# A change to a kernel

A Trainium2 kernel in raw Bass. Each change is traced through the code before it is run; then its result is given, and at the end why.

## The inputs

The reference program's inputs, by name, type and shape:

~~~text
L0_attn_x: float32 [1, 2048, 128]
L0_attn_kernel: float32 [3, 16, 128, 64]
L0_attn_WO: float32 [1, 1024, 128]
L0_ffn_W1: float32 [512, 128]
L0_ffn_b1: float32 [512]
L0_ffn_W2: float32 [128, 512]
L0_ffn_b2: float32 [128]
L1_attn_qkv_w: float32 [3072, 128]
L1_attn_out_w: float32 [128, 1024]
L1_attn_bias_p: float32 [16, 1, 1]
L1_attn_bias_a: float32 [16, 1, 1]
L1_attn_rope_freqs: float32 [32]
L1_ffn_Wr: float32 [128, 8]
L1_ffn_br: float32 [8]
L1_ffn_ln_g: float32 [128]
L1_ffn_ln_b: float32 [128]
L1_ffn_W1: float32 [8, 128, 512]
L1_ffn_b1: float32 [8, 512]
L1_ffn_W2: float32 [8, 512, 128]
L1_ffn_b2: float32 [8, 128]
~~~

## The kernel

This version passes the check below. Parts that the changes do not touch are left out, as marked.

~~~python
import concourse.bass as bass
from concourse import mybir
from contextlib import ExitStack
F32 = mybir.dt.float32
F16 = mybir.dt.float16
BF16 = mybir.dt.bfloat16
ALU = mybir.AluOpType
ACT = mybir.ActivationFunctionType
AX = mybir.AxisListType
P = 128
D = 128
S = 2048
H = 16
DH = 64
NT = S // P
QC = 512
NC = S // QC
NCH = H * NC
NS = NT // 2
FF = 512
FT = FF // P
NE = 8
LN_EPS = 1e-05
PEAK_MIN = 1e-15
MAXROW = P
RING = 6
LAG = 2
ROUND = 12582912.0
LINE = 2 * S
# ... lines 30 to 36 stand in the diff
    def sb(self, name, shape, dt=F32):
        return self.ctx.enter_context(self.nc.sbuf_tensor(name, shape, dt))
    def ps(self, name, shape, dt=F32):
        return self.ctx.enter_context(self.nc.psum_tensor(name, shape, dt))
    def sem(self, name):
        return self.ctx.enter_context(self.nc.semaphore(name))
def flat(ap):
    return ap.rearrange("p a b -> p (a b)")
def constants_stage(nc, k, x):
    with ExitStack() as ctx:
        m = Memory(nc, ctx)
        zeroed, made, loaded = m.sem("c_zeroed"), m.sem("c_made"), m.sem("c_loaded")
        block = ctx.enter_context(nc.Block())
        @block.sync
        def _(sp):
            sp.dma_start(k.x[:, :, :], x.rearrange("a (t p) m -> p (a t) m", p=P)).then_inc(loaded, 16)
            sp.wait_ge(loaded, 16)
        @block.gpsimd
        def _(pool):
            nc.gpsimd.memset(k.ident[:, :], 0.0).then_inc(zeroed, 1)
            nc.gpsimd.memset(k.ones[:, :], 1.0)
            pool.wait_ge(zeroed, 1)
            nc.gpsimd.affine_select(out=k.ident[:, :], in_=k.ident[:, :], compare_op=ALU.not_equal, fill=1.0,
                                    base=0, pattern=[[-1, P]], channel_multiplier=1).then_inc(made, 1)
            pool.wait_ge(made, 1)
            nc.gpsimd.tensor_copy(k.ident16[:, :], k.ident[:, :])
def layernorm_stage(nc, k, tag, src, dst, dstT, affine=None):
    with ExitStack() as ctx:
        m = Memory(nc, ctx)
        stats, mv = m.sb(tag + "stats", [P, NT, 6]), m.sb(tag + "mv", [P, NT, 2])
        std, rstd = m.sb(tag + "std", [P, NT]), m.sb(tag + "rstd", [P, NT])
        tp = m.ps(tag + "tp", [P, 4, 4, P])
        stats_done, mv_done, var_done = m.sem(tag + "stats_done"), m.sem(tag + "mv_done"), m.sem(tag + "var_done")
        std_done, rstd_done, tile_done = m.sem(tag + "std_done"), m.sem(tag + "rstd_done"), m.sem(tag + "tile_done")
        turned, copied, scaled = m.sem(tag + "turned"), m.sem(tag + "copied"), m.sem(tag + "scaled")
        block = ctx.enter_context(nc.Block())
        @block.vector
        def _(ve):
            for t in range(NT):
                nc.vector.bn_stats(stats[:, t, :], src[:, t, :]).then_inc(stats_done, 1)
            for t in range(NT):
                ve.wait_ge(stats_done, t + 1)
                nc.vector.bn_aggr(mv[:, t, :], stats[:, t, :]).then_inc(mv_done, 1)
            ve.wait_ge(mv_done, NT)
            nc.vector.tensor_scalar(std[:, :], mv[:, :, 1], LN_EPS, None, ALU.add).then_inc(var_done, 1)
            ve.wait_ge(std_done, 1)
            nc.vector.reciprocal(rstd[:, :], std[:, :]).then_inc(rstd_done, 1)
            ve.wait_ge(rstd_done, 1)
            if affine is not None:
                ve.wait_ge(affine[2], 32)
            for t in range(NT):
                ins = nc.vector.tensor_scalar(dst[:, t, :], src[:, t, :], mv[:, t, 0:1], rstd[:, t:t + 1],
                                              ALU.subtract, ALU.mult)
                if affine is None:
                    ins.then_inc(tile_done, 1)
                else:
                    gain, shift, _ = affine
                    ins.then_inc(scaled, 1)
                    ve.wait_ge(scaled, 2 * t + 1)
                    nc.vector.tensor_tensor(dst[:, t, :], dst[:, t, :], gain, ALU.mult).then_inc(scaled, 1)
                    ve.wait_ge(scaled, 2 * t + 2)
                    nc.vector.tensor_tensor(dst[:, t, :], dst[:, t, :], shift, ALU.add).then_inc(tile_done, 1)
        @block.tensor
        def _(pe):
            for t in range(NT):
                pe.wait_ge(tile_done, t + 1)
                nc.tensor.transpose(tp[:, t // 4, t % 4, :], dst[:, t, :], k.ident[:, :]).then_inc(turned, 1)
        @block.scalar
        def _(act):
            act.wait_ge(var_done, 1)
            nc.scalar.activation(std[:, :], std[:, :], ACT.Sqrt).then_inc(std_done, 1)
            for g in range(4):
                act.wait_ge(turned, 4 * g + 4)
                nc.scalar.activation(dstT[:, 4 * g * P:4 * (g + 1) * P], flat(tp[:, g, :, :]), ACT.Copy)\
                   .then_inc(copied, 1)
def ternary_ffn_stage(nc, k, W1, b1, W2, b2, gate):
    with ExitStack() as ctx:
        m = Memory(nc, ctx)
        w = m.sb("tf_w", [P, 2, FF])
        mag = m.sb("tf_mag", [P, 2, FF])
        part, scale = m.sb("tf_part", [P, 2]), m.sb("tf_scale", [P, 2])
# ... lines 118 to 123 left out
        loaded, mags, summed, scaled = m.sem("tf_loaded"), m.sem("tf_mags"), m.sem("tf_summed"), m.sem("tf_scaled")
        chain, turned, copied = m.sem("tf_chain"), m.sem("tf_turned"), m.sem("tf_copied")
        up, act_done, down, gated = m.sem("tf_up"), m.sem("tf_act"), m.sem("tf_down"), m.sem("tf_gated")
# ... lines 127 to 136 left out
        def _(act):
# ... lines 138 to 140 left out
            for i in range(2):
                act.wait_ge(turned, i + 1)
                nc.scalar.activation(wT[:, i, :], ps[:, 1 + i, :], ACT.Copy).then_inc(copied, 1)
            for j in range(FT):
                for c in range(NC):
                    n = NC * j + c
                    act.wait_ge(up, n + 1)
                    nc.scalar.activation(hT[:, j, c * QC:(c + 1) * QC], ps[:, n % 4, :], ACT.Gelu,
                                         bias=bias1[:, j:j + 1]).then_inc(act_done, 1)
            for g in range(NT // 4):
                act.wait_ge(down, g + 1)
                nc.scalar.activation(flat(gate[:, 4 * g:4 * g + 4, :]), ps[:, 4 + g, :], ACT.Silu).then_inc(gated, 1)
        @block.vector
        def _(ve):
# ... lines 155 to 161 left out
            for i in range(2):
                link(nc.vector.reduce_sum(part[:, i:i + 1], mag[:, i, :], AX.X))
            ve.wait_ge(summed, 1)
            link(nc.vector.tensor_scalar(scale[:, :], ps[:, 0, 0:2], 1.0 / (FF * D), 1e-08, ALU.mult, ALU.max))
            link(nc.vector.tensor_scalar(above[:, :], scale[:, :], 0.5, None, ALU.mult))
            link(nc.vector.tensor_scalar(below[:, :], scale[:, :], -0.5, None, ALU.mult))
            for i in range(2):
# ... lines 169 to 172 left out
                nc.vector.tensor_tensor(t[:, i, :], t[:, i, :], w[:, i, :], ALU.add).then_inc(scaled, 1)
        @block.tensor
        def _(pe):
            pe.wait_ge(chain, 2)
            nc.tensor.matmul(ps[:, 0, 0:2], k.ones[:, 0:P], part[:, :], start=True, stop=True).then_inc(summed, 1)
            for i in range(2):
                pe.wait_ge(scaled, i + 1)
                for j in range(FT):
                    last = nc.tensor.transpose(ps[:, 1 + i, j * P:(j + 1) * P], t[:, i, j * P:(j + 1) * P],
                                               k.ident[:, :])
                last.then_inc(turned, 1)
            pe.wait_ge(copied, 2)
            for j in range(FT):
                for c in range(NC):
                    n = NC * j + c
                    if n >= 4:
                        pe.wait_ge(act_done, n - 3)
                    nc.tensor.matmul(ps[:, n % 4, :], wT[:, 0, j * P:(j + 1) * P], k.xnT[:, c * QC:(c + 1) * QC],
                                     start=True, stop=True).then_inc(up, 1)
            pe.wait_ge(act_done, FT * NC)
            for q in range(NT):
# ... lines 194 to 197 left out
                last = nc.tensor.matmul(o, k.ones[0:1, 0:P], bias2[:, :], start=False, stop=True)
                if q % 4 == 3:
                    last.then_inc(down, 1)
# ... lines 201 to 205 left out
def start_weight_loads(nc, k, w, W, Wo, loaded):
    with nc.Block() as block:
        @block.sync
        def _(sp):
# ... lines 210 to 212 left out
            for half in range(2):
                sp.dma_start(k.wo[half * DH:(half + 1) * DH, :, :],
                             Wo[0].rearrange("(d h) m -> d h m", h=H)).then_inc(loaded, 16)
def turn_weights_stage(nc, k, w, Wqkv, Wo):
    with ExitStack() as ctx:
# ... lines 218 to 222 left out
        loaded, loaded_o, turned, copied = m.sem("tw_loaded"), m.sem("tw_loaded_o"), m.sem("tw_turned"), m.sem("tw_copied")
# ... lines 224 to 231 left out
        def _(pe):
            pe.wait_ge(loaded, 16)
            for g in range(NG):
# ... lines 235 to 238 left out
                for q in range(4):
                    t = 4 * g + q
                    src = raw[:, t, :] if t < NW else out2[:, t - NW, :, :].rearrange("p a d -> p (a d)")
                    last = nc.tensor.transpose(ps[:, g % 8, q, :], src, k.ident[:, :])
                last.then_inc(turned, 1)
        @block.scalar
        def _(act):
            for g in range(NG):
# ... lines 247 to 251 left out
                else:
                    dst = flat(k.wo[:, n - NW:n - NW + 4, :])
                nc.scalar.activation(dst, flat(ps[:, g % 8, :, :]), ACT.Copy).then_inc(copied, 1)
# ... lines 255 to 257 left out
def rope_stage(nc, k, table, freqs):
    with ExitStack() as ctx:
# ... lines 260 to 263 left out
        loaded, counted, chain, reduced, done_ = (m.sem("rp_loaded"), m.sem("rp_counted"), m.sem("rp_chain"),
                                                  m.sem("rp_reduced"), m.sem("rp_done"))
# ... lines 266 to 275 left out
        def _(ve):
# ... lines 277 to 286 left out
            for i in range(2):
                quarter = 0.25 if i == 0 else 0.0
                r = table[:, i, :]
                link(nc.vector.tensor_scalar(turns[:, :], ang[:, :], 0.15915494309189535, quarter, ALU.mult, ALU.add))
                link(nc.vector.tensor_scalar(turns[:, :], turns[:, :], ROUND, ROUND, ALU.add, ALU.subtract))
                for j, part in enumerate(TWO_PI_PARTS):
                    link(nc.vector.scalar_tensor_tensor(r, turns[:, :], -part, ang[:, :] if j == 0 else r,
                                                        ALU.mult, ALU.add))
                if i == 0:
                    link(nc.vector.tensor_scalar(r, r, HALF_PI, None, ALU.add))
# ... lines 297 to 302 left out
def bias_stage(nc, k, bias_p, bias_a):
    with ExitStack() as ctx:
# ... lines 305 to 308 left out
        loaded, counted, chain, ready = m.sem("bs_loaded"), m.sem("bs_counted"), m.sem("bs_chain"), m.sem("bs_ready")
        logged, biased, stored = m.sem("bs_logged"), m.sem("bs_biased"), m.sem("bs_stored")
# ... lines 311 to 324 left out
        def _(ve):
# ... lines 326 to 331 left out
            link(nc.vector.reciprocal(unit[:, :], k.sscale[0:H, :]))
# ... lines 333 to 341 left out
        def _(act):
# ... lines 343 to 345 left out
            nc.scalar.activation(dist[:, :], dist[:, :], ACT.Ln, scale=a[:, 0:1], bias=k.ones[0:H, 0:1])\
               .then_inc(logged, 1)
def qkv_stage(nc, k, layer, w, softmax_scale, rope=None, weights=None):
    rotate = rope is not None
    with ExitStack() as ctx:
        m = Memory(nc, ctx)
        g = f"q{layer}_"
# ... lines 353 to 357 left out
        NB = 4
# ... lines 359 to 362 left out
        chain, turned, peaked = m.sem(g + "chain"), m.sem(g + "turned"), m.sem(g + "peaked")
        job, high, low, stored = m.sem(g + "job"), m.sem(g + "high"), m.sem(g + "low"), [m.sem(g + "stored0"), m.sem(g + "stored1")]
        wready, scaled = m.sem(g + "wready"), m.sem(g + "scaled")
        prod, rot = m.sem(g + "prod"), m.sem(g + "rot")
# ... lines 367 to 380 left out
        def _(ve):
# ... lines 382 to 397 left out
            link(nc.vector.reciprocal(inv[:, :], bc[:, :]))
# ... lines 399 to 408 left out
            nc.vector.tensor_scalar(flat(k.wo[:, :, :]), flat(k.wo[:, :, :]), bc[:, 2:3], None, ALU.mult)
# ... lines 410 to 431 left out
                    if j == len(pairs) - 1:
                        rotated_low(j)
                    continue
                n = NV + j
                b = (j // 2) % 2
                if j // 2 >= 2:
                    ve.wait_ge(stored[b], 32 * (j // 4))
                ve.wait_ge(high, n + 1)
                sl = slice(half * 1024, (half + 1) * 1024)
                nc.vector.tensor_tensor(ol[:, b, sl], ps[:, n % NB, :], oh[:, b, sl], ALU.subtract).then_inc(low, 1)
        @block.scalar
        def _(act):
            for n in range(NV):
                act.wait_ge(job, n + 1)
                nc.scalar.activation(k.va[:, n, 0:512], ps[:, n % NB, 0:512], ACT.Copy).then_inc(high, 1)
            for j, (pr, i, half) in enumerate(pairs):
                n = NV + j
                b = (j // 2) % 2
                if j // 2 >= 2:
                    act.wait_ge(stored[b], 32 * (j // 4))
                if rotate:
                    act.wait_ge(rot, j + 1)
                    src = t1[:, j % 2, :]
                else:
                    act.wait_ge(job, n + 1)
                    src = ps[:, n % NB, :]
                nc.scalar.activation(oh[:, b, half * 1024:(half + 1) * 1024], src, ACT.Copy).then_inc(high, 1)
        if rotate:
            @block.gpsimd
            def _(pool):
                for j in range(len(pairs)):
                    pool.wait_ge(prod, 2 * j + 2)
                    nc.gpsimd.tensor_tensor(t1[:, j % 2, :], t1[:, j % 2, :], t2[:, j % 2, :], ALU.add)\
                      .then_inc(rot, 1)
        @block.tensor
        def _(pe):
            pe.wait_ge(scaled, 1)
            nc.tensor.transpose(ps[0:3, 0, 0:P], bc[:, :], k.ident[:, :]).then_inc(turned, 1)
            pe.wait_ge(scaled, 2)
            nc.tensor.matmul(ps[:, 1, 0:3], k.ones[0:3, 0:P], diag[:, :], start=True, stop=True).then_inc(peaked, 1)
            pe.wait_ge(wready, 1)
            for n in range(NV):
                if n >= NB:
                    pe.wait_ge(low, n - NB + 1)
                    pe.wait_ge(high, n - NB + 1)
                for c in range(2):
                    last = nc.tensor.matmul(ps[:, n % NB, c * 512:(c + 1) * 512], k.xnT[:, n * P:(n + 1) * P],
                                            w[:, 2, c * 512:(c + 1) * 512], start=True, stop=True)
                last.then_inc(job, 1)
            pe.wait_ge(wready, 5 if rotate else 3)
            for j, (pr, i, half) in enumerate(pairs):
                if rotate:
                    if j == 0:
                        pe.wait_ge(low, NV)
                        pe.wait_ge(high, NV)
                    if j >= 2:
                        pe.wait_ge(prod, 2 * (j - 1))
                    for c in range(2):
                        q0 = half * 1024 + c * 512
                        for u, mat in enumerate((w, wsw)):
                            last = nc.tensor.matmul(ps[:, 2 * (j % 2) + u, c * 512:(c + 1) * 512],
                                                    mat[:, i, pr * P:(pr + 1) * P], k.xnT[:, q0:q0 + 512],
                                                    start=True, stop=True)
                    last.then_inc(job, 1)
                    continue
                n = NV + j
                pe.wait_ge(low, n - NB + 1)
                pe.wait_ge(high, n - NB + 1)
                for c in range(2):
                    q0 = half * 1024 + c * 512
                    last = nc.tensor.matmul(ps[:, n % NB, c * 512:(c + 1) * 512], w[:, i, pr * P:(pr + 1) * P],
                                            k.xnT[:, q0:q0 + 512], start=True, stop=True)
                last.then_inc(job, 1)
def attention_stage(nc, k, layer, bias=False):
    with ExitStack() as ctx:
        m = Memory(nc, ctx)
        g = f"a{layer}_"
        qh, ql = m.sb(g + "qh", [P, 2 * S], F16), m.sb(g + "ql", [P, 2 * S], F16)
        kh, kl = m.sb(g + "kh", [P, 2 * S], F16), m.sb(g + "kl", [P, 2 * S], F16)
        lower = m.sb(g + "lower", [P, P], F16)
# ... lines 512 to 518 stand in the diff
        st = m.ps(g + "st", [P, 2, 2 * QC])
        jb = m.ps(g + "jb", [P, 2 * QC])
        ov = m.ps(g + "ov", [P, QC])
        xb = m.ps(g + "xb", [P, QC])
# ... lines 523 to 528 stand in the diff
        row_ready, row_done = m.sem(g + "row_ready"), m.sem(g + "row_done")
# ... lines 530 to 536 stand in the diff
        block = ctx.enter_context(nc.Block())
        def summed_by(step):
            n, s = divmod(step, NS)
            return pool_adds * n + min(max(1, s), pool_adds)
        @block.sync
        def _(sp):
            for h in range(H):
                if h >= 1:
                    sp.wait_ge(loaded, 16 * loads * h)
                if h >= 2:
                    sp.wait_ge(st_read, NS * NC * (h - 1))
                at = slice((h % 2) * S, (h % 2 + 1) * S)
                pr, half = h // 2, slice((h % 2) * DH, (h % 2 + 1) * DH)
                for low in (slice(0, DH), slice(DH, P)):
                    sp.dma_start(qh[low, at], k.qk_high[0, pr][half, :]).then_inc(loaded, 16)
                    sp.dma_start(kh[low, at], k.qk_high[1, pr][half, :]).then_inc(loaded, 16)
                    sp.dma_start(ql[low, at], k.qk_low[0, pr][half, :]).then_inc(loaded, 16)
                    sp.dma_start(kl[low, at], k.qk_low[1, pr][half, :]).then_inc(loaded, 16)
                if bias:
                    sp.dma_start(tab[:, h % 2, :], k.bias_rows(h)).then_inc(loaded, 16)
        @block.tensor
        def _(pe):
            def maxima(n, j):
                if j == 0 and n % NC == 0:
                    pe.wait_ge(loaded, 16 * loads * (n // NC + 1))
                if NJ * n + j >= 1:
                    pe.wait_ge(max_done, NJ * n + j)
                base = (n // NC % 2) * S
                q0 = base + (n % NC) * QC + (j // 2) * P
                k0 = base + (j % 2) * 2 * QC
                nc.tensor.matmul(jb[:, 0:QC], qh[0:DH, q0:q0 + P], kh[0:DH, k0:k0 + QC], start=True, stop=True)
                nc.tensor.matmul(jb[:, QC:2 * QC], qh[DH:P, q0:q0 + P], kh[DH:P, k0 + QC:k0 + 2 * QC],
# ... lines 569 to 576 stand in the diff
                last.then_inc(row_ready, 1)
            def scores(n, s):
                step = NS * n + s
                base = (n // NC % 2) * S
                q0 = base + (n % NC) * QC
                if s == 0:
                    pe.wait_ge(row_done, n + 1)
                if step >= 2:
                    pe.wait_ge(st_read, step - 1)
                for r, (keys, queries) in enumerate(((kh, qh), (kh, ql), (kl, qh), (lower, rows))):
                    for t in range(2):
                        half = slice(t * DH, (t + 1) * DH)
                        k0 = base + (2 * s + t) * P
                        w = lower[half, :] if r == 3 else keys[half, k0:k0 + P]
                        x = rows[half, n % 2, :] if r == 3 else queries[half, q0:q0 + QC]
                        last = nc.tensor.matmul(st[:, step % 2, t * QC:(t + 1) * QC], w, x,
                                                start=(r == 0), stop=(r == 3))
                last.then_inc(st_ready, 1)
            def values(n, s):
                step = NS * n + s
                pe.wait_ge(exp_done, step + 1)
                if s == 0 and n >= 1:
                    pe.wait_ge(ov_saved, n)
                h = n // NC
                for t in range(2):
                    last = nc.tensor.matmul(ov[t * DH:(t + 1) * DH, :], k.va[:, 2 * s + t, h * DH:(h + 1) * DH],
# ... lines 603 to 626 stand in the diff
                maxima(0, j)
            row(0)
            for j in range(NJ):
                maxima(1, j)
            def ahead(n, s):
# ... lines 632 to 641 stand in the diff
                for s in range(NS):
                    step = NS * n + s
                    if bias:
                        if step + 1 < NCH * NS:
                            scores(*divmod(step + 1, NS))
                        ahead(n, s)
                        between(n, s)
                    elif s % 2 == 0:
                        ahead(n, s)
                        scores(n, s)
                        scores(n, s + 1)
                        ahead(n, s + 1)
                        between(n, s + 1)
                    if s % 2 == 0 and step >= LAG:
                        values(*divmod(step - LAG, NS))
# ... lines 657 to 664 stand in the diff
                act.wait_ge(merged, n + 1)
                if n >= 1:
                    act.wait_ge(row_ready, n)
                nc.scalar.activation(m4w[:, :, 0:DH + 1:DH], m4[:, :].unsqueeze(2).broadcast_to([P, 4, 2]), ACT.Copy,
                                     scale=1.0 / MAXROW).then_inc(m4_done, 1)
            def row(n):
                act.wait_ge(row_ready, n + 1)
                nc.scalar.activation(rows[:, n % 2, :], xb[:, :], ACT.Copy).then_inc(row_done, 1)
            def exponent(n, s):
                step = NS * n + s
                r = step % RING
                if bias:
                    act.wait_ge(added, step + 1)
                    nc.scalar.activation(prob[:, r, :], prob[:, r, :], ACT.Exp, scale=k.sscale[:, 0:1])\
                       .then_inc(exp_done, 1)
                else:
                    act.wait_ge(st_ready, step + 1)
                    if step >= RING:
                        act.wait_ge(pv_done, step - RING + 1)
                        act.wait_ge(summed, summed_by(step - RING))
                    nc.scalar.activation(prob[:, r, :], st[:, step % 2, :], ACT.Exp, scale=k.sscale[:, 0:1])\
                       .then_inc(exp_done, 1)
# ... lines 687 to 694 stand in the diff
            for n in range(NCH):
                for s in range(NS):
# ... lines 697 to 707 stand in the diff
                ve.wait_ge(max_ready, NJ * n + j + 1)
                if bias:
                    c0 = 2 * QC + (n % NC) * QC + (j // 2) * P - (j % 2) * 2 * QC
                    nc.vector.tensor_tensor_reduce(
                        out=junk[:, :], in0=jb[:, :], in1=tab[:, n // NC % 2, c0:c0 + 2 * QC][:, ::-1], scale=1.0,
                        scalar=-3.0e38, op0=ALU.add, op1=ALU.max, accum_out=mx[:, j // 2, j % 2:j % 2 + 1])\
                      .then_inc(max_done, 1)
                else:
                    nc.vector.reduce_max(mx[:, j // 2, j % 2:j % 2 + 1], jb[:, :], AX.X).then_inc(max_done, 1)
            def merge(n):
                ve.wait_ge(max_done, NJ * n + NJ)
                if n >= 1:
                    ve.wait_ge(m4_done, n)
                nc.vector.tensor_reduce(m4[:, :], mx[:, :, :], AX.X, ALU.max).then_inc(merged, 1)
                ve.wait_ge(merged, n + 1)
            def add_bias(n, s):
                step = NS * n + s
                ve.wait_ge(st_ready, step + 1)
                if step >= RING:
                    ve.wait_ge(pv_done, step - RING + 1)
                    ve.wait_ge(summed, summed_by(step - RING))
                c0 = S - QC + 2 * s * P - (n % NC) * QC
                first = tab[:, n // NC % 2, c0:c0 + QC]
                window = bass.AP(first.tensor, first.offset, [first.ap[0], [P, 2], [1, QC]])
# ... lines 732 to 745 stand in the diff
            for j in range(NJ):
                maxima(0, j)
            merge(0)
            for j in range(NJ):
                maxima(1, j)
            for n in range(NCH):
                if n + 1 < NCH:
                    merge(n + 1)
                for s in range(NS):
                    if bias:
# ... lines 756 to 767 stand in the diff
            for piece in pieces:
                nc.gpsimd.memset(piece, 0.0).then_inc(zeroed, 1)
# ... lines 770 to 779 stand in the diff
                    first = prob[:, (step - 1) % RING, :] if s == 1 else t
                    if s >= 2:
                        pool.wait_ge(summed, pool_adds * n + s - 1)
# ... lines 783 to 788 stand in the diff
        prod, summed, stored = m.sem(f"m{layer}_prod"), m.sem(f"m{layer}_sum"), m.sem(f"m{layer}_stored")
        block = ctx.enter_context(nc.Block())
        @block.vector
        def _(ve):
            for t in range(NT):
                nc.vector.tensor_tensor(k.acc[:, t, :], k.acc[:, t, :], gate[:, t, :], ALU.mult).then_inc(prod, 1)
            for t in range(NT):
                ve.wait_ge(prod, t + 1)
                nc.vector.tensor_tensor(k.x[:, t, :], k.x[:, t, :], k.acc[:, t, :], ALU.add).then_inc(summed, 1)
        if out is not None:
            @block.sync
            def _(sp):
                o = out.rearrange("a (t p) m -> p (a t) m", p=P)
                for q in range(4):
                    sp.wait_ge(summed, 4 * q + 4)
                    sp.dma_start(o[:, 4 * q:4 * q + 4, :], k.x[:, 4 * q:4 * q + 4, :]).then_inc(stored, 16)
                sp.wait_ge(stored, 64)
def experts_stage(nc, k, t):
    with ExitStack() as outer:
        mo = Memory(nc, outer)
        nT = mo.sb("ex_nT", [D, S])
        onehot = mo.sb("ex_onehot", [P, NT, NE])
        oneT, oneT16 = mo.sb("ex_oneT", [NE, S]), mo.sb("ex_oneT16", [NE, S], F16)
        prob = mo.sb("ex_prob", [P, NT])
        w1, w2 = mo.sb("ex_w1", [D, NE, FF]), mo.sb("ex_w2", [P, FT, NE, D])
        gain, shift = mo.sb("ex_gain", [P, D]), mo.sb("ex_shift", [P, D])
        affine_loaded, weights_loaded = mo.sem("ex_affine_loaded"), mo.sem("ex_weights_loaded")
        def start_loads(sp):
            sp.dma_start(gain[:, :], t["L1_ffn_ln_g"].partition_broadcast(P)).then_inc(affine_loaded, 16)
            sp.dma_start(shift[:, :], t["L1_ffn_ln_b"].partition_broadcast(P)).then_inc(affine_loaded, 16)
            sp.dma_start(w1[:, :, :], t["L1_ffn_W1"].rearrange("e m f -> m e f")).then_inc(weights_loaded, 16)
            for j in range(FT):
                sp.dma_start(w2[:, j, :, :], t["L1_ffn_W2"][:, j * P:(j + 1) * P, :].rearrange("e f d -> f e d"))\
                  .then_inc(weights_loaded, 16)
        router_stage(nc, k, t, onehot, oneT, oneT16, prob, start_loads)
        layernorm_stage(nc, k, "n2_", k.xn, k.acc, nT, affine=(gain[:, :], shift[:, :], affine_loaded))
        expert_products_stage(nc, k, t, nT, onehot, oneT, oneT16, prob, w1, w2, weights_loaded)
def router_stage(nc, k, t, onehot, oneT, oneT16, prob, start_loads):
    with ExitStack() as ctx:
        m = Memory(nc, ctx)
        wr, br = m.sb("rt_w", [D, NE]), m.sb("rt_b", [1, NE])
        logit, rank = m.sb("rt_logit", [P, NT, NE]), m.sb("rt_rank", [P, NT, NE])
        ranki = m.sb("rt_ranki", [P, NT, NE], mybir.dt.int32)
        e, top = m.sb("rt_e", [P, NT, NE]), m.sb("rt_top", [P, NT])
        ps = m.ps("rt_ps", [P, NT, NE])
        tp = m.ps("rt_tp", [NE, 4, 512])
        loaded, made, counted, chain = m.sem("rt_loaded"), m.sem("rt_made"), m.sem("rt_counted"), m.sem("rt_chain")
        shifted, exped, chosen, turned, copied = (m.sem("rt_shifted"), m.sem("rt_exped"), m.sem("rt_chosen"),
                                                  m.sem("rt_turned"), m.sem("rt_copied"))
        block = ctx.enter_context(nc.Block())
        @block.sync
        def _(sp):
            sp.dma_start(wr[:, :], t["L1_ffn_Wr"]).then_inc(loaded, 16)
            sp.dma_start(br[:, :], t["L1_ffn_br"].rearrange("(a e) -> a e", a=1)).then_inc(loaded, 16)
            start_loads(sp)
        @block.gpsimd
        def _(pool):
            nc.gpsimd.iota(ranki[:, :, :], pattern=[[0, NT], [-1, NE]], base=NE, channel_multiplier=0)\
              .then_inc(counted, 1)
        @block.tensor
        def _(pe):
            pe.wait_ge(loaded, 32)
            for q in range(NT):
                nc.tensor.matmul(ps[:, q, :], k.xnT[:, q * P:(q + 1) * P], wr[:, :], start=(q == 0), stop=False,
                                 skip_group_check=True)
                last = nc.tensor.matmul(ps[:, q, :], k.ones[0:1, 0:P], br[:, :], start=False, stop=True,
                                        skip_group_check=True)
            last.then_inc(made, 1)
            pe.wait_ge(chosen, 1)
            for q in range(NT):
                last = nc.tensor.transpose(tp[:, q // 4, (q % 4) * P:(q % 4 + 1) * P], onehot[:, q, :], k.ident[:, :])
            last.then_inc(turned, 1)
        @block.vector
        def _(ve):
            done = 0
            def link(ins):
                nonlocal done
                done += 1
                ins.then_inc(chain, 1)
                ve.wait_ge(chain, done)
# ... lines 869 to 881 left out
            link(nc.vector.tensor_reduce(prob[:, :], e[:, :, :], AX.X, ALU.add))
            link(nc.vector.reciprocal(prob[:, :], prob[:, :]))
        @block.scalar
        def _(act):
# ... lines 886 to 888 left out
            for c in range(4):
                nc.scalar.activation(oneT[:, c * 512:(c + 1) * 512], tp[:, c, :], ACT.Copy).then_inc(copied, 1)
                nc.scalar.activation(oneT16[:, c * 512:(c + 1) * 512], tp[:, c, :], ACT.Copy).then_inc(copied, 1)
def expert_products_stage(nc, k, t, nT, onehot, oneT, oneT16, prob, w1, w2, weights_loaded):
    with ExitStack() as ctx:
# ... lines 894 to 896 left out
        room = flat(k.va[:, :, :])
        masked = room[:, 0:2 * NE * QC].rearrange("p (b e q) -> p b e q", b=2, e=NE)
        hT = room[:, 2 * NE * QC:2 * (NE + FT) * QC].rearrange("p (b j q) -> p b j q", b=2, j=FT)
        mk = m.ps("ep_mk", [P, 2, QC])
        up = m.ps("ep_up", [P, 2, QC])
        dn = m.ps("ep_dn", [P, 2, 512])
        bb = m.ps("ep_bb", [P, 512])
        loaded, picked, spread, maskd = m.sem("ep_loaded"), m.sem("ep_picked"), m.sem("ep_spread"), m.sem("ep_masked")
        up_done, relu_done, dn_done, sum_done = m.sem("ep_up"), m.sem("ep_relu"), m.sem("ep_dn"), m.sem("ep_sum")
        biased, chain, gated = m.sem("ep_biased"), m.sem("ep_chain"), m.sem("ep_gated")
        y = k.acc
# ... lines 908 to 913 left out
        def _(pe):
            pe.wait_ge(picked, 1)
            def masks(c):
                for e in range(NE):
# ... lines 918 to 920 left out
                    nc.tensor.matmul(mk[:, n % 2, :], pick[:, e, :], oneT16[:, c * QC:(c + 1) * QC],
# ... lines 922 to 925 left out
            for c in range(NC):
                pe.wait_ge(maskd, NE * (c + 1))
                for j in range(FT):
# ... lines 929 to 931 left out
                    nc.tensor.matmul(up[:, n % 2, :], b1[:, j * P:(j + 1) * P], oneT[:, c * QC:(c + 1) * QC],
                                     start=True, stop=False)
                    for e in range(NE):
                        last = nc.tensor.matmul(up[:, n % 2, :], w1[:, e, j * P:(j + 1) * P], masked[:, c % 2, e, :],
                                                start=False, stop=(e == NE - 1))
                    last.then_inc(up_done, 1)
                if c + 1 < NC:
                    masks(c + 1)
                pe.wait_ge(relu_done, FT * (c + 1))
                for q in range(4):
# ... lines 942 to 945 left out
                    for half in range(2):
                        for j in range(FT):
                            last = nc.tensor.matmul(
# ... lines 949 to 951 left out
                    last.then_inc(dn_done, 1)
        @block.vector
        def _(ve):
            nc.vector.tensor_copy(pick[:, :, :], k.ident[0:NE, 0:NE].unsqueeze(2).broadcast_to([NE, NE, P]))\
              .then_inc(picked, 1)
            def mask(c):
                for e in range(NE):
                    n = NE * c + e
                    ve.wait_ge(spread, n + 1)
                    nc.vector.tensor_tensor(masked[:, c % 2, e, :], mk[:, n % 2, :], nT[:, c * QC:(c + 1) * QC],
# ... lines 962 to 964 left out
            for c in range(NC):
                if c + 1 < NC:
# ... lines 967 to 969 left out
                for q in range(4):
# ... lines 971 to 974 left out
                    for e in range(NE):
                        ve.wait_ge(chain, done)
                        ins = nc.vector.scalar_tensor_tensor(
                            y[:, n, :], dn[:, e // 4, (e % 4) * D:(e % 4 + 1) * D], onehot[:, n, e:e + 1],
                            y[:, n, :], ALU.mult, ALU.add)
# ... lines 980 to 985 left out
        def _(act):
            for c in range(NC):
# ... lines 988 to 993 left out
            for n in range(NT):
                act.wait_ge(sum_done, n + 1)
                nc.scalar.activation(k.gate[:, n, :], y[:, n, :], ACT.Silu, scale=prob[:, n:n + 1]).then_inc(gated, 1)
class Shared:
    pass
def build(nc, t, out):
    with ExitStack() as ctx:
# ... lines 1001 to 1003 left out
        k.room = m.sb("room", [P, RING * 2 * QC])
        k.xn = k.room[:, 0:NT * D].rearrange("p (t d) -> p t d", d=D)
        k.xnT = k.room[:, NT * D:NT * D + S]
        k.acc = m.sb("acc", [P, NT, D])
        k.gate = m.sb("gate", [P, NT, D])
        k.va = m.sb("va", [P, NT, H * DH])
        k.wo = m.sb("wo", [P, H, D])
        k.sscale = m.sb("sscale", [P, 1])
        k.ident, k.ident16 = m.sb("ident", [P, P]), m.sb("ident16", [P, P], F16)
        k.ones = m.sb("ones", [P, P])
# ... lines 1014 to 1035 left out
        attention_stage(nc, k, 1, bias=True)
# ... lines 1037 to 1055 left out
~~~

## The check

Each version is built for the chip and then run in the instruction-level simulator with its race detector on. The run must end, and the outputs must be finite and agree with the reference within bounds. A version can fail by a data race, a semaphore race, a deadlock, NaN or inf, wrong values, a read of memory that it has not written, or a refusal by the build. The simulator fills memory that was never written with NaN and refuses most reads of bytes that still belong to an earlier tile.

## Change 1, to the kernel above

~~~diff
--- before.py
+++ after.py
@@ -30,7 +30,7 @@
 BW = S - P + S - QC + QC
 AHEAD = 2
 NJ = 8
-ROW_STEP, OUT_STEPS = 5, (3, 7)
+SUM_STEP, ROW_STEP, OUT_STEP = (3, 4), (5, 2), (7, 6)
 class Memory:
     def __init__(self, nc, ctx):
         self.nc, self.ctx = nc, ctx
@@ -512,7 +512,7 @@
         rows = m.sb(g + "rows", [P, 2, QC], F16)
         m4w = m.sb(g + "m4w", [P, 4, P], F16)
         mx, m4 = m.sb(g + "mx", [P, 4, 2]), m.sb(g + "m4", [P, 4])
-        rs = m.sb(g + "rs", [P, 2, 2])
+        rs = m.sb(g + "rs", [P, 4])
         total = m.sb(g + "total", [P, 2, 2 * QC])
         osb = m.sb(g + "osb", [P, QC])
         prob = k.room[:, :].rearrange("p (r w) -> p r w", r=RING)
@@ -523,6 +523,7 @@
         if bias:
             tab = m.sb(g + "tab", [P, 2, BW])
             junk = m.sb(g + "junk", [P, 2 * QC], BF16)
+            part = m.sb(g + "part", [P, QC])
         ones_set, loaded = m.sem(g + "ones_set"), m.sem(g + "loaded")
         max_ready, max_done = m.sem(g + "max_ready"), m.sem(g + "max_done")
         merged, m4_done = m.sem(g + "merged"), m.sem(g + "m4_done")
@@ -530,7 +531,9 @@
         st_ready, exp_done, added = m.sem(g + "st_ready"), m.sem(g + "exp_done"), m.sem(g + "added")
         zeroed, summed, folded = m.sem(g + "zeroed"), m.sem(g + "summed"), m.sem(g + "folded")
         pv_done, ov_saved = m.sem(g + "pv_done"), m.sem(g + "ov_saved")
-        proj_ready, proj_done, rs_done = m.sem(g + "proj_ready"), m.sem(g + "proj_done"), m.sem(g + "rs_done")
+        sum_ready, rs_done = m.sem(g + "sum_ready"), m.sem(g + "rs_done")
+        proj_ready, proj_done, accumulated = m.sem(g + "proj_ready"), m.sem(g + "proj_done"), m.sem(g + "accumulated")
+        sum_step, row_step, out_step = SUM_STEP[layer], ROW_STEP[layer], OUT_STEP[layer]
         st_read = added if bias else exp_done
         loads = 8 + (1 if bias else 0)
         pool_adds = NS - 1
@@ -569,8 +572,10 @@
                                  start=True, stop=True).then_inc(max_ready, 1)
             def row(n):
                 pe.wait_ge(m4_done, n + 1)
-                if n >= 2:
-                    pe.wait_ge(proj_done, 2 * (n - 2) + 1)
+                if bias and n >= 3:
+                    pe.wait_ge(proj_done, n - 2)
+                if not bias and n >= 2:
+                    pe.wait_ge(rs_done, n - 1)
                 for t in range(4):
                     last = nc.tensor.matmul(xb[:, t * P:(t + 1) * P], m4w[:, t, :], k.ident16[:, :],
                                             start=True, stop=True)
@@ -603,24 +608,22 @@
                                             prob[:, step % RING, t * QC:(t + 1) * QC],
                                             start=(s == 0), stop=(s == NS - 1))
                 last.then_inc(pv_done, 1)
-            def project(n, e):
-                if e == 0:
-                    pe.wait_ge(ov_saved, n + 1)
-                    pe.wait_ge(folded, n + 1)
-                    pe.wait_ge(row_done, n + 1)
-                    if n >= 1:
-                        pe.wait_ge(proj_done, 2 * n)
-                else:
-                    pe.wait_ge(row_done, min(n + 3, NCH))
-                    pe.wait_ge(proj_done, 2 * n + 1)
-                for t in range(2):
-                    q = (2 * e + t) * P
-                    nc.tensor.matmul(xb[:, 2 * P + t:2 * P + t + 1], total[:, n % 2, q:q + P], k.ones[:, 0:1],
-                                     start=(t == 0), stop=True, skip_group_check=True)
-                for t in range(2):
-                    q = (2 * e + t) * P
-                    last = nc.tensor.matmul(xb[:, t * P:(t + 1) * P], osb[:, q:q + P], k.wo[:, n // NC, :],
-                                            start=False, stop=True, skip_group_check=True)
+            def sums(n):
+                pe.wait_ge(folded, n + 1)
+                pe.wait_ge(row_done, min(n + 3, NCH) if bias else n + 2)
+                if n >= 1:
+                    pe.wait_ge(proj_done, n)
+                for q in range(4):
+                    last = nc.tensor.matmul(xb[:, q:q + 1], total[:, n % 2, q * P:(q + 1) * P], k.ones[:, 0:1],
+                                            start=(q == 0), stop=True, skip_group_check=True)
+                last.then_inc(sum_ready, 1)
+            def project(n):
+                pe.wait_ge(ov_saved, n + 1)
+                pe.wait_ge(rs_done, n + 1)
+                pe.wait_ge(row_done, min(n + 3, NCH))
+                for q in range(4):
+                    last = nc.tensor.matmul(xb[:, q * P:(q + 1) * P], osb[:, q * P:(q + 1) * P], k.wo[:, n // NC, :],
+                                            start=True, stop=True)
                 last.then_inc(proj_ready, 1)
             pe.wait_ge(ones_set, 2)
             for j in range(NJ):
@@ -632,10 +635,12 @@
                 if n + AHEAD < NCH:
                     maxima(n + AHEAD, s)
             def between(n, s):
-                if s == ROW_STEP and n + 1 < NCH:
+                if s == row_step and n + 1 < NCH:
                     row(n + 1)
-                if s in OUT_STEPS and n >= 1:
-                    project(n - 1, OUT_STEPS.index(s))
+                if s == sum_step and n >= 1:
+                    sums(n - 1)
+                if s == out_step and n >= 1:
+                    project(n - 1)
             if bias:
                 scores(0, 0)
             for n in range(NCH):
@@ -657,8 +662,8 @@
                         values(*divmod(step - LAG + 1, NS))
             for s in range(NS - LAG, NS):
                 values(NCH - 1, s)
-            for e in range(2):
-                project(NCH - 1, e)
+            sums(NCH - 1)
+            project(NCH - 1)
         @block.scalar
         def _(act):
             def divide_maxima(n):
@@ -687,8 +692,16 @@
             def copy_out(n):
                 act.wait_ge(pv_done, NS * (n + 1))
                 if n >= 1:
-                    act.wait_ge(proj_ready, 2 * n)
+                    act.wait_ge(proj_ready, n)
                 nc.scalar.activation(osb[:, :], ov[:, :], ACT.Copy).then_inc(ov_saved, 1)
+            def scale(n):
+                act.wait_ge(proj_ready, n + 1)
+                if n >= 1:
+                    act.wait_ge(accumulated, n)
+                for q in range(4):
+                    last = nc.scalar.activation(part[:, q * P:(q + 1) * P], xb[:, q * P:(q + 1) * P], ACT.Copy,
+                                                scale=rs[:, q:q + 1])
+                last.then_inc(proj_done, 1)
             act.wait_ge(ones_set, 2)
             divide_maxima(0)
             row(0)
@@ -697,11 +710,15 @@
                     exponent(n, s)
                     if s == (0 if bias else 1) and n >= 1:
                         copy_out(n - 1)
-                    if s == 2 and n + 1 < NCH:
+                    if s == (0 if bias else 2) and n + 1 < NCH:
                         divide_maxima(n + 1)
-                    if s == ROW_STEP and n + 1 < NCH:
+                    if s == row_step and n + 1 < NCH:
                         row(n + 1)
+                    if bias and s == out_step and n >= 1:
+                        scale(n - 1)
             copy_out(NCH - 1)
+            if bias:
+                scale(NCH - 1)
         @block.vector
         def _(ve):
             def maxima(n, j):
@@ -732,14 +749,16 @@
                 p = prob[:, step % RING, :].rearrange("p (t q) -> p t q", t=2)
                 x = st[:, step % 2, :].rearrange("p (t q) -> p t q", t=2)
                 nc.vector.tensor_tensor(p[:, :, ::-1], x[:, :, ::-1], window, ALU.add).then_inc(added, 1)
-            def invert(n, e):
-                ve.wait_ge(proj_ready, 2 * n + e + 1)
-                nc.vector.reciprocal(rs[:, e, :], xb[:, 2 * P:2 * P + 2]).then_inc(rs_done, 1)
-            def accumulate(n, e):
-                ve.wait_ge(rs_done, 2 * n + e + 1)
-                for t in range(2):
-                    a = k.acc[:, (n % NC) * 4 + 2 * e + t, :]
-                    last = nc.vector.scalar_tensor_tensor(a, xb[:, t * P:(t + 1) * P], rs[:, e, t:t + 1], a,
+            def invert(n):
+                ve.wait_ge(sum_ready, n + 1)
+                if n >= 1:
+                    ve.wait_ge(proj_done, n)
+                nc.vector.reciprocal(rs[:, :], xb[:, 0:4]).then_inc(rs_done, 1)
+            def accumulate(n):
+                ve.wait_ge(proj_ready, n + 1)
+                for q in range(4):
+                    a = k.acc[:, (n % NC) * 4 + q, :]
+                    last = nc.vector.scalar_tensor_tensor(a, xb[:, q * P:(q + 1) * P], rs[:, q:q + 1], a,
                                                           ALU.mult, ALU.add)
                 last.then_inc(proj_done, 1)
             ve.wait_ge(ones_set, 2)
@@ -756,12 +775,13 @@
                         add_bias(n, s)
                     if n + AHEAD < NCH:
                         maxima(n + AHEAD, s)
-                    if s in OUT_STEPS and n >= 1:
-                        invert(n - 1, OUT_STEPS.index(s))
-                        accumulate(n - 1, OUT_STEPS.index(s))
-            for e in range(2):
-                invert(NCH - 1, e)
-                accumulate(NCH - 1, e)
+                    if s == sum_step and n >= 1:
+                        invert(n - 1)
+                    if not bias and s == out_step and n >= 1:
+                        accumulate(n - 1)
+            invert(NCH - 1)
+            if not bias:
+                accumulate(NCH - 1)
         @block.gpsimd
         def _(pool):
             pieces = (flat(m4w[:, :, :]), lower[:, :], flat(k.acc[:, :, :]))
@@ -770,10 +790,16 @@
             pool.wait_ge(zeroed, len(pieces))
             nc.gpsimd.memset(lower[0:1, :], -float(MAXROW)).then_inc(ones_set, 1)
             nc.gpsimd.memset(lower[DH:DH + 1, :], -float(MAXROW)).then_inc(ones_set, 1)
+            def add_part(n):
+                pool.wait_ge(proj_done, n + 1)
+                if n >= NC:
+                    pool.wait_ge(accumulated, n - NC + 1)
+                a = flat(k.acc[:, (n % NC) * 4:(n % NC + 1) * 4, :])
+                nc.gpsimd.tensor_tensor(a, a, part[:, :], ALU.add).then_inc(accumulated, 1)
             for n in range(NCH):
                 t = total[:, n % 2, :]
                 if n >= 2:
-                    pool.wait_ge(proj_ready, 2 * (n - 1))
+                    pool.wait_ge(sum_ready, n - 1)
                 for s in range(1, pool_adds + 1):
                     step = NS * n + s
                     pool.wait_ge(exp_done, step + 1)
@@ -783,6 +809,10 @@
                     nc.gpsimd.tensor_tensor(t, first, prob[:, step % RING, :], ALU.add).then_inc(summed, 1)
                 pool.wait_ge(summed, pool_adds * (n + 1))
                 nc.gpsimd.tensor_tensor(t[:, 0:QC], t[:, 0:QC], t[:, QC:2 * QC], ALU.add).then_inc(folded, 1)
+                if bias and n >= 1:
+                    add_part(n - 1)
+            if bias:
+                add_part(NCH - 1)
 def combine_stage(nc, k, layer, gate, out=None):
     with ExitStack() as ctx:
         m = Memory(nc, ctx)
~~~

### Trace

1. The diff in order.
   - Constants: per-layer `SUM_STEP, ROW_STEP, OUT_STEP = (3, 4), (5, 2), (7, 6)`; layer 0 gets 3/5/7, layer 1 gets 4/2/6.
   - `rs` becomes `[P, 4]`; `part` `[P, QC]` F32 is new when `bias`.
   - Semaphores `sum_ready` and `accumulated` are new; `proj_ready`, `proj_done` and `rs_done` now count once per n.
   - PE `row(n)`: its wait for the `xb` bank changes.
   - PE `project(n, e)` is split into `sums(n)` (`xb[:, 0:4]`) and `project(n)` (all of `xb`); `between` and the tail change.
   - ACT: `copy_out` waits `proj_ready` n; `scale(n)` is new (reads `xb` and `rs`, writes `part`); the `divide_maxima` step moves for bias.
   - VE: `invert(n)` reads four columns; `accumulate(n)` only without bias.
   - Pool: waits `sum_ready`; `add_part(n)` adds `part` into `k.acc`.

2. Constants of the runs: NC = 2048/512 = 4, NCH = 16·4 = 64, NS = 8. `layer` indexes two-entry tuples. The printed call is `attention_stage(nc, k, 1, bias=True)`. The layer 0 call lies in left-out lines; the default `bias=False` and every `not bias` branch belong to it.

3. Does PE reach the chosen steps? Without bias, `between(n, s + 1)` runs only for odd arguments 1, 3, 5, 7, and layer 0's steps 3, 5, 7 are all odd. With bias, `between(n, s)` runs for every s. No block is skipped.

4. Layer 0, middle trip n = 10: is `xb` handed over safely?
   - `sums(9)` at s=3 waits `folded` 10, `row_done` 11 and `proj_done` 9. Eleven row copies means `row(10)`, issued in trip 9, has been read out; `proj_done` 9 means `accumulate(8)` has finished with `xb`.
   - `row(11)` at s=5 waits `m4_done` 12 and `rs_done` 10, so `invert(9)` has read `xb[:, 0:4]`.
   - `project(9)` at s=7 waits `ov_saved` 10, `rs_done` 10 and `row_done` 12, so `row(11)` has been copied.
   - `accumulate(9)` waits `proj_ready` 10, and PE raised that after waiting `rs_done` 10, so `rs` is ordered too.
   
   The hand-over holds.

5. Layer 0, first trips. `row(0)` precedes `scores(0, 0)`, which waits `row_done` 1, so `row(1)` at n=0, s=5 finds `xb` read. It has no `rs_done` wait, and no sums exist yet. At n=1, `sums(0)` waits `folded` 1 and `row_done` 2; both rows have been copied by then. `row(2)` waits `rs_done` 1. This closes.

6. Can layer 0 circle in the middle? `sums(9)` needs `folded` 10, so Pool needs exponent step 79, whose scores are already issued. Pool's own reuse wait in trip 9 is `sum_ready` 8, given by `sums(7)` in PE trip 8. VE runs `maxima(12, 3)` before `invert(9)`, so PE's next `ahead(10, 4)` is not held by that invert. ACT's `row(11)` follows `divide_maxima(11)` at s=2. `copy_out(9)` waits `pv_done` 80 and `proj_ready` 9; values for steps 78 and 79 are issued before `between(10, 3)`, and `project(8)` was in trip 9. No cycle in the middle.

7. The last trip. At n=63, `between` skips `row`, since `n + 1 < NCH` fails. `sums(62)` waits `row_done` 62 + 2 = 64. `project(62)` waits `min(65, 64)` = 64. Both are reachable.

   After the loop PE runs `sums(NCH - 1)`, that is `sums(63)`. Its line is `pe.wait_ge(row_done, min(n + 3, NCH) if bias else n + 2)`. The conditional encloses the whole `min`, so without bias the value is 63 + 2 = 65, with no cap.

8. How many increments can `row_done` get? The only one is on ACT: `nc.scalar.activation(rows[:, n % 2, :], xb[:, :], ACT.Copy).then_inc(row_done, 1)`. ACT calls `row(0)` once before its loop, then `row(n + 1)` under `s == row_step and n + 1 < NCH`, for n = 0 to 62. That is 1 + 63 = 64. The name `g + "row_done"` is per layer and allocated inside this stage, so nothing carries over. The old code waited `n + 1` = 64 in `project(63, 0)`, which was met. The new wait for 65 can never be met.

9. Consequence at the tail. PE stops before the final sums, so `sum_ready` stays at 63. VE's `invert(63)` waits `sum_ready` 64 and stops. Neither queue can go on, and the block of the layer does not end.

10. Could layer 1 fail at build first? Its new operands:
    - `scale=rs[:, q:q + 1]` is a per-partition pointer operand, legal on ACT by the Trainium skill's ScalarE page.
    - `add_part` uses `part` and `k.acc`, both SBUF, so the PSUM page's rule that GpSimd cannot touch PSUM is kept.
    - Growth is `part`, 2 KiB per partition; the total cannot be formed from the printed lines.
    
    `part` is written by `scale(n)` before Pool's `proj_done` n+1 wait.

11. Layer 1 hand-over, trip n = 10: `row(11)` at s=2 waits `proj_done` 9, so `scale(8)` has read `xb`. `sums(9)` at s=4 waits `row_done` 12 and `proj_done` 9. `project(9)` at s=6 waits `rs_done` 10. `scale(9)` waits `accumulated` 9, so Pool's `add_part(8)` has read `part`. `invert(9)` waits `proj_done` 9, so `scale(8)` has read `rs`. At the tail, `min(66, 64)` = 64 is reachable. `add_part(63)` follows the final `scale(63)`.

12. Accumulation flags: `sums` uses `start=(q == 0)` and then writes columns 1 to 3 with clear bits, which overwrite by the PSUM page. `project` uses `start=True` on each slice; each group is a single matmul, so clearing the bank's bits loses no partial sum. Values stay right.

13. Weighing. Buffer ordering closed in both layers, and no operand is visibly illegal. The one certain fault is the layer 0 tail: `row_done` needs 65 while the code supplies 64, on every schedule. A space refusal for 2 KiB of `part` is a remote alternative. The forecast is a hang at `sums(63)` of the layer without bias.

Verdict before the run: it deadlocks (chance of passing: 3 in 100).

### Result

The version deadlocked.

~~~text
DeadlockException: Deadlock detected!
simulate(): machine quiescent with 5 timeline(s) still parked — deadlock:
  Core 0: PE is stuck at I-10263 (EventSemaphore, just before kernel.py:617): a0_row_done (Sem143) is 64 and must be >= 65. Everything found on this core that adds to it has run; ACT I-12777 (Activation, kernel.py:677) is the last in program order.
  Core 0: SP is stuck at I-16107 (EventSemaphore, just after kernel.py:557): barrier_Pool_Activation_PE_DVE_SP_release (Sem97) is 0 and must be >= 1. PL I-16110 (EventSemaphore) would add 4, but comes 1 instruction after I-16109, where PL is stuck; 11 more instructions would add to it.
  Core 0: PL is stuck at I-16109 (EventSemaphore, just after kernel.py:811): barrier_Pool_Activation_PE_DVE_SP_gather (Sem96) is 2 and must be >= 4. ACT I-16163 (Drain, just before kernel.py:107) would add 1, but comes 1 instruction after I-16101, where ACT is stuck; 45 more instructions would add to it.
  Core 0: DVE is stuck at I-14610 (EventSemaphore, just before kernel.py:756): a0_sum_ready (Sem152) is 63 and must be >= 64. PE I-10267 (Matmult, kernel.py:617) would add 1, but comes 4 instructions after I-10263, where PE is stuck.
  Core 0: ACT is stuck at I-16101 (EventSemaphore, just after kernel.py:696): barrier_Pool_Activation_PE_DVE_SP_release (Sem97) is 0 and must be >= 1. PL I-16110 (EventSemaphore) would add 4, but comes 1 instruction after I-16109, where PL is stuck; 11 more instructions would add to it.
~~~

## Trying a fix

Steps 7 to 9 found this fault: PE's `a0_row_done` is 64 and must be 65 in `sums(63)`, and DVE's `a0_sum_ready` stays at 63. The repair must cap both branches at `NCH`; the bias branch and `project` already have it.

~~~diff
--- before.py
+++ after.py
@@ -611,5 +611,5 @@
             def sums(n):
                 pe.wait_ge(folded, n + 1)
-                pe.wait_ge(row_done, min(n + 3, NCH) if bias else n + 2)
+                pe.wait_ge(row_done, min(n + 3 if bias else n + 2, NCH))
                 if n >= 1:
                     pe.wait_ge(proj_done, n)
~~~

Only the wait of `sums(63)` without bias changes, from 65 to 64, which ACT supplies. All 64 row copies are then counted, and with `proj_done` 63, which shows that `accumulate(62)` has finished with it, `xb` is free. `invert(63)`, `project(63)` and `accumulate(63)` follow. The build has already accepted the operands and the space for `part`. The risk left is layer 1, which has not run yet: its `scale` and `add_part` hand-over reads as closed, but a race there could have been hidden. Chance of passing: 88 in 100.

The patched version passed the check.

The run confirms that the wait of 64 is met and that layer 1, which the deadlock had hidden, also passes; the patched version was not run on a chip. The patch cures the fault. It alters one value, the wait of `sums(63)` without bias, so it gives up no part of the change. `project(n)` already caps its wait, and the printed lines show no other place to mend.

## Why change 1 failed

The deciding rule is that a wait for more than the increments that can occur add up to never ends; it follows from the code. Before the change, the first half of `project` waited for `n + 1`, and the second half capped its look-ahead with `min(n + 3, NCH)`. A chip would hang too: the Trainium skill's page on hangs names unsatisfiable semaphore waits as a cause.

The trace in hindsight. Steps 7 and 8 decided it, and step 9 also foresaw where DVE would stand.

The deadlock came in the simulation, so the build had already accepted the space for `part` that step 10 left open. The pass of the patched version shows that the layer 1 hand-over of step 11 holds in the simulator. Step 2 rested layer 0 on a left-out call with the default `bias=False`; the prefix `a0_` and the count of 65 in the message fit only the branch without bias. The trace named no second fault.

To carry over. When a loop body is also called once after the loop, put the last index into every wait that looks ahead and count the increments that exist. In a wait with a conditional expression, check whether the `min` cap covers both branches.
